# A change to a kernel

A Trainium2 kernel in raw Bass for eight cores. Each change is traced through the code before it is run; then its result is given, and at the end why.

## The inputs

From the reference program:

~~~python
kernel_name = 'mk_recurrent_d1_jaxref_2048_cb9241'
def setup_inputs(seed: int = 0):
    np.random.seed(seed)
    _w = jnp.asarray
    def _L0_attn_setup():
        import jax, jax.numpy as jnp
        import numpy as np
        B, L, DM, H, N = (4, 4096, 2048, 32, 128)
        HD = DM // H
        key = jax.random.key(seed)
        ks = jax.random.split(key, 6)
        x = jax.random.normal(ks[0], (B, L, DM), dtype=jnp.float32)
        Wx = jax.random.normal(ks[1], (DM, 2 * N + H), dtype=jnp.float32) * 0.02
        Wg = jax.random.normal(ks[2], (DM, DM), dtype=jnp.float32) * 0.02
        bg = jnp.zeros((DM,), dtype=jnp.float32)
        Wo = jax.random.normal(ks[3], (DM, DM), dtype=jnp.float32) * 0.02
        A = -1.0 + 0.1 * jax.random.normal(ks[4], (H, N), dtype=jnp.float32)
        Dp = jnp.ones((H,), dtype=jnp.float32)
        return {'x': x, 'Wx': Wx, 'Wg': Wg, 'bg': bg, 'Wo': Wo, 'A': A, 'Dp': Dp}
    _L0_attn_in = _L0_attn_setup()
    def _L0_ffn_setup():
        import jax, jax.numpy as jnp
        import numpy as np
        DIM = 2048
        INNER = 8192
        EPS_RMS = 1e-06
        EPS_Q = 1e-05
        def simple_rms_norm(x, dim):
            rms = jnp.sqrt(jnp.mean(x * x, axis=-1, keepdims=True) + EPS_RMS)
            return x / rms * dim ** (-0.5)
        def activation_quant(x):
            scale = 127.0 / jnp.clip(jnp.max(jnp.abs(x), axis=-1, keepdims=True), EPS_Q)
            return jnp.clip(jnp.round(x * scale), -128, 127) / scale
        def weight_quant(w):
            return jnp.sign(w) * jnp.mean(jnp.abs(w))
        def bit_linear(x, w, b, dim_in):
            x_norm = simple_rms_norm(x, dim_in)
            x_q = activation_quant(x_norm)
            w_q = weight_quant(w)
            return jnp.einsum('bsd,od->bso', x_q, w_q) + b
        key = jax.random.key(seed)
        k1, k2, k3, k4, k5 = jax.random.split(key, 5)
        bound1 = 1.0 / np.sqrt(DIM)
        bound2 = 1.0 / np.sqrt(INNER)
        return {'x': jax.random.normal(k1, (4, 2048, DIM), dtype=jnp.float32), 'w1': jax.random.uniform(k2, (INNER, DIM), jnp.float32, -bound1, bound1), 'b1': jax.random.uniform(k3, (INNER,), jnp.float32, -bound1, bound1), 'w2': jax.random.uniform(k4, (DIM, INNER), jnp.float32, -bound2, bound2), 'b2': jax.random.uniform(k5, (DIM,), jnp.float32, -bound2, bound2)}
    _L0_ffn_in = _L0_ffn_setup()
    _d = {
        "L0_attn_x": _L0_attn_in["x"],
        "L0_attn_Wx": _L0_attn_in["Wx"],
        "L0_attn_Wg": _L0_attn_in["Wg"],
        "L0_attn_bg": _L0_attn_in["bg"],
        "L0_attn_Wo": _L0_attn_in["Wo"],
        "L0_attn_A": _L0_attn_in["A"],
        "L0_attn_Dp": _L0_attn_in["Dp"],
        "L0_ffn_w1": _L0_ffn_in["w1"],
        "L0_ffn_b1": _L0_ffn_in["b1"],
        "L0_ffn_w2": _L0_ffn_in["w2"],
        "L0_ffn_b2": _L0_ffn_in["b2"],
    }
    _x0 = _d["L0_attn_x"]
    _d["L0_attn_x"] = jax.random.normal(jax.random.fold_in(jax.random.key(seed), 1), (4, 2048, 2048), dtype=_x0.dtype)
    del _x0
    return _d
~~~

## The kernel

This version passes the check below. Parts that the changes do not touch are left out, as marked.

~~~python
import numpy as np
import ml_dtypes
from contextlib import ExitStack
import concourse.bass as bass
import concourse.mybir as mybir
from concourse.bass_utils import run_bass_kernel_spmd
F32 = mybir.dt.float32
BF16 = mybir.dt.bfloat16
I32 = mybir.dt.int32
AF = mybir.ActivationFunctionType
ALU = mybir.AluOpType
AX = mybir.AxisListType
B_, T, D = 4, 2048, 2048
H, N, HD = 32, 128, 64
INNER = 8192
TOWN = 1024
NCORES = 8
SQD = float(np.sqrt(D))
MAGIC = 12582912.0
def build_program():
    nc = bass.Bass("TRN2", target_bir_lowering=False)
    def dram(name, shape, dt, kind="ExternalInput"):
        return nc.dram_tensor(name, shape, dt, kind=kind).ap()
# ... lines 24 to 33 left out
    w2_hbm = dram("w2blk", [64, 128, 2048], F32)
# ... lines 35 to 44 left out
    EARLY = [[(0, 0)], [(0, 1)], [(1, 0), (1, 1), (0, 2)], [(1, 2), (0, 3), (1, 3)],
             [(2, 0), (2, 1), (0, 4), (1, 4)], [(2, 2), (2, 3), (0, 5), (1, 5)],
             [(2, 4), (2, 5), (0, 6), (1, 6)], [(2, 6), (0, 7), (1, 7), (2, 7)]]
    NE = sum(len(tile) for tile in EARLY)
    GROUPS = [g for tile in EARLY for g in tile] + [(ib, t) for ib in range(3, 16) for t in range(8)]
    BLOCK_END = [max(n for n, g in enumerate(GROUPS) if g[0] == ib) + 1 for ib in range(16)]
    def early_groups(L):
        first = sum(len(g) for g in EARLY[:L])
        return range(first, first + len(EARLY[L]))
    def sign_of(n):
        return 4 * (n // 8 + 1) + (n % 8) // 2 if n % 2 == 0 and n // 8 < 15 else None
    def resum_of(n):
        return (n - 65) // 4 if n >= 65 and n % 4 == 1 else None
    def own_turn(n):
        return n - 32 if 32 <= n < 40 else None
    def other_factors_of(n):
        if n in (32, 36):
            return 8 + (n - 32) // 4
        return 10 + (n - 44) // 2 if 44 <= n < 56 and n % 2 == 0 else None
    def other_turn(n):
        return 8 + (n - 41) // 2 if 41 <= n < 56 and n % 2 else None
    def turn_of(n):
        return own_turn(n) if own_turn(n) is not None else other_turn(n)
    def proj_step(n):
        return n - 56 if 56 <= n < 60 else None
    U0 = 61
    def unit_of(n):
        return n - U0 if U0 <= n < U0 + 64 else None
    def weigh_of(n):
        return (n - U0 - 4) // 2 if n >= U0 + 4 and (n - U0) % 2 == 0 else None
    def ysum_of(n):
        return (n - U0 - 6) // 2 if n >= U0 + 6 and (n - U0) % 2 == 0 else None
# ... lines 77 to 87 left out
    ORDER2 = []
# ... lines 89 to 92 left out
    SIGNS2 = [sum(s for _, s, _ in ORDER2[:i + 1]) for i in range(len(ORDER2))]
    SUMS2 = [sum(a for _, _, a in ORDER2[:i + 1]) for i in range(len(ORDER2))]
    PLACE2 = {q: i for i, (q, sign, _) in enumerate(ORDER2) if sign}
    LAST_SUM = max(i for i in range(len(ORDER2)) if ORDER2[i][2])
    def sums_upto(q):
        return [i for i in range(PLACE2[q] + 1) if ORDER2[i][2]]
    def f2_tile_end(db, t):
        return 8 * (16 * db + 15) + t + 1 if db < 3 else 8 * 60 + 4 * (t + 1)
    with ExitStack() as ctx:
        base = nc.sbuf_base
        base = (base + 31) // 32 * 32
        def sb(name, at, cols, dt):
            return nc.alloc_sbuf_tensor_at(name, [128, cols], dt, offset=base + at)
        KB = 1024
        ls = sb("ls", 0, 48, F32)
        magic = sb("magic", 192, 1, F32)
        qsm = sb("qsm", 256, 128, F32)
        eyeb = sb("eyeb_t", 768, 128, BF16)
        At = sb("At_t", 1024, 32, F32)
        Dpc = sb("Dpc_t", 1152, 16, F32)
# ... lines 113 to 117 left out
        onesf = sb("onesf", 2688, 128, F32)
        hs = sb("hs", 3200, 24, F32)
        maskc = sb("maskc_t", 3328, 1, F32)
        pexp = sb("pexp", 3360, 2, F32)
# ... lines 122 to 142 left out
        d_t = [sb(f"d{i}", (134 + 4 * i) * KB, TOWN, F32) for i in range(6)]
        a_t = [sb("a0", 158 * KB, TOWN, F32), sb("a1", 162 * KB, TOWN, F32), sb("a2", 190 * KB, TOWN, F32)]
        yhl = sb("yhl", 194 * KB, TOWN, BF16)
        WgB = [sb("WgB0", 196 * KB, 2048, BF16), sb("WgB1", 201 * KB, 2048, BF16), sb("WgB2", 190 * KB, 2048, BF16)]
        gt = sb("gt", 134 * KB, TOWN, F32)
        sf = sb("sf", 138 * KB, TOWN, F32)
        yfB = sb("yfB", 158 * KB, 16 * TOWN, BF16)
        b1B = sb("b1B_t", 6 * KB, INNER, F32)
        row = sb("row", 102 * KB, INNER, F32)
        k2c = [sb(f"k2c{i}", (134 + 2 * i) * KB, 1024, BF16) for i in range(2)]
        sev = [sb("sev0", 138 * KB, 512, F32), sb("sev1", 140 * KB, 512, F32), sb("sev2", 4 * KB, 512, F32)]
        WoB = [sb("WoB0", 142 * KB, 16 * 512, BF16), sb("WoB1", 190 * KB, 16 * 512, BF16)]
        k2T = ([sb(f"k2T{i}", (38 + 16 * i) * KB, INNER, BF16) for i in range(4)]
               + [sb("k2T4", 158 * KB, INNER, BF16), sb("k2T5", 174 * KB, INNER, BF16),
                  sb("k2T6", 142 * KB, INNER, BF16), sb("k2T7", 190 * KB, INNER, BF16)])
        w2f = [sb(f"w2f{i}", (6 + 8 * i) * KB, 2048, F32) for i in range(3)]
        sg2 = [sb(f"sg2_{i}", at * KB, 2048, BF16) for i, at in enumerate((30, 34, 102, 106))]
        b2B = [sb(f"b2B{i}", (118 + 2 * i) * KB, 512, F32) for i in range(2)]
        al2B = sb("al2B", 3584, 128, F32)
        zb8 = [sb(f"zb8_{i}", (126 + 2 * i) * KB, 512, F32) for i in range(8)]
        zb = [sb(f"zb{i}", at * KB, 512, F32) for i, at in enumerate((110, 112, 114, 116, 122, 124))]
        sin = [sb(f"sin{i}", (126 + 2 * i) * KB, 512, F32) for i in range(4)]
        xin = [sb(f"xin{i}", (134 + 2 * i) * KB, 512, F32) for i in range(4)]
        sin8 = [sb(f"sin8_{i}", (6 + 2 * i) * KB, 512, F32) for i in range(8)]
        xin8 = [sb(f"xin8_{i}", (22 + 2 * i) * KB, 512, F32) for i in range(4)]
        pm = ctx.enter_context(nc.psum_tensor("pm", [128, 4096], F32))
        pmb = pm.bitcast(BF16)
        def S(name):
            return ctx.enter_context(nc.semaphore(name))
# ... lines 172 to 175 left out
        st, pw_done = S("ln_stat"), S("pw_done")
        magic_set, q1a_done = S("magic_set"), S("q1a_done")
        bn_done, pin_done, nb_done, mm_done = S("bn_done"), S("pin_done"), S("nb_done"), S("mm_done")
        xn_done, v_done, k1_done = S("xn_done"), S("v_done"), S("k1_done")
# ... lines 180 to 184 left out
        s1_out = [S(f"s1_out{i}") for i in range(4)]
        al_v, al_p = S("al_dve"), S("al_pe")
        wx_in, sel_in = S("wx_in"), S("sel_in")
        pB_done, pE_done, pC_done = S("pB_done"), S("pE_done"), S("pC_done")
        eB_set, e_set, hi_set, lo_set, C_set = S("eB_set"), S("e_set"), S("hi_set"), S("lo_set"), S("C_set")
        pu_done, dm_done, ln_done, ex_done, dd_done = S("pu_done"), S("dm_done"), S("ln_done"), S("ex_done"), S("dd_done")
        sc_done, yp_done, py_done = S("sc_done"), S("yp_done"), S("py_done")
        yhi_set, ylo_set = S("yhi_set"), S("ylo_set")
        wg_in = [S(f"wg_in{i}") for i in range(3)]
        pg_done, pyb_done, gt_done, sf_done, yf_done = S("pg_done"), S("pyb_done"), S("gt_done"), S("sf_done"), S("yf_done")
        b1_in = S("b1_in")
        row_in = [S(f"row_in{i}") for i in range(4)]
        z_done, ge_done, sq2_done, mx_done = S("z_done"), S("ge_done"), S("sq2_done"), S("mx_done")
        hst, pw2_done = S("row_stat"), S("pw2_done")
        q1_done, q2_done, tp_done, tev_done = S("q1_done"), S("q2_done"), S("tp_done"), S("tev_done")
        wo_in = [S(f"wo_in{i}") for i in range(2)]
        wo_done, sev_done = S("wo_done"), S("sev_done")
        s_out = [S(f"s_out{i}") for i in range(3)]
        w2_in, w2p_in = [S(f"w2_in{i}") for i in range(3)], [S(f"w2p_in{i}") for i in range(3)]
        sgn2, abs2, f2_done = S("sgn2"), S("abs2"), S("f2_done")
        ev2_dve, ev2_act = S("ev2_dve"), S("ev2_act")
        S2_out = [S(f"S2_out{i}") for i in range(8)]
        al2_v, al2_out, al2_in = S("al2_dve"), S("al2_out"), S("al2_in")
        b2_in = [S(f"b2_in{i}") for i in range(2)]
# ... lines 209 to 215 left out
        def bank(b):
            return pm[:, b * 512:(b + 1) * 512]
        def bank_bf(b):
            return pmb[:, b * 1024:(b + 1) * 1024]
        def w2_ready(i):
            first = PLACE2[48]
            if i < first:
                return w2_in[i % 3], 16 * (i // 3 + 1)
            return w2p_in[i % 3], 16 * ((i - first) // 3 + 1)
        def s_place(v):
            return sin[v % 4] if v < 24 else sin8[v - 24]
        def x_place(v):
            return xin[v % 4] if v < 24 else xin8[v - 24] if v < 28 else xin[v - 28]
        def s_ready(v):
            return (s_in[v % 4], 16 * (v // 4 + 1)) if v < 24 else (s8_in[v - 24], 16)
        def x_ready(v):
            return (xf_in[v % 4], 16 * (v // 4 + 1)) if v < 24 else (x8_in[v - 24], 16)
        def gate_banks(c):
            return pm[:, 3072:4096] if c % 2 else pm[:, 0:1024]
        def spread_banks(c):
            return pm[:, 2048:3072] if c % 2 else pm[:, 1024:2048]
        def sl_of(ib):
            return sl[ib] if ib < 4 else sl[ib % 2]
        def xl_ready(L):
            if L < 3:
                return xh_in[L], 16
            if L < 8:
                return xo_in[L % 3], 16 * (L // 3)
            return x_in[L % 2], 16 * ((L - 8) // 2 + 1)
        def x_tile(L):
            return xo[L % 3] if L < 8 else xt[L % 2]
        def normed_tile(L):
            return xno[L] if L < 8 else xnb[L % 2]
        def w1_ready(i):
            return w1_in[i % 3], 16 * (i // 3 + 1)
        def wo_of(t):
            return range((0, 10, 18, 25, 32)[min(t, 4)], (10, 18, 25, 32, 32)[min(t, 4)])
        def wo_bank(u):
            return bank((0, 1, 2, 3, 6, 7)[u % 6])
        def by_chunks(dst, i, half):
            return dst.rearrange("p (k t) -> p k t", k=16)[:, 8 * half:8 * half + 8, i * 128:(i + 1) * 128]
        def src_bank(b):
            return bank_bf(b).rearrange("p (k t) -> p k t", k=8)
        @block.sync
        def _(e):
            for i, (q, sign, summed) in enumerate(ORDER1):
                if i < 2:
                    e.dma_start(out=xo[i][:], in_=x_hbm[TOWN + i * 128:TOWN + (i + 1) * 128, :]).then_inc(xh_in[i], 16)
# ... lines 264 to 270 left out
                        e.wait_ge(resum1, RESUMS1[i - 3])
                e.dma_start(out=w1f[i % 3][:], in_=w1_hbm[q]).then_inc(w1_in[i % 3], 16)
            e.wait_ge(f1_done, 128)
            for i in range(4):
                e.wait_ge(s1_out[i], 16 * 32)
            e.dma_start(out=b1B[:], in_=b1B_hbm).then_inc(b1_in, 16)
            e.wait_ge(sgn1, 64)
            e.wait_ge(abs1, 48)
            e.wait_ge(resum1, 16)
            for t in range(8):
                for c in range(4):
                    if t >= 1:
                        e.wait_ge(q2_done, 8 * (t - 1) + 2 * c + 2)
                    e.dma_start(out=row[:, c * 2048:(c + 1) * 2048].rearrange("p (b i) -> p b i", b=4),
                                in_=S1_hbm[t, 4 * c:4 * c + 4].rearrange("b p i -> p b i")).then_inc(row_in[c], 16)
            e.wait_ge(z_done, 32)
            def b2_load(db):
                e.dma_start(out=b2B[db % 2][:], in_=b2B_hbm[:, db * 512:(db + 1) * 512]).then_inc(b2_in[db % 2], 16)
            def final_loads(v):
                db, t = v // 8, v % 8
                if v in (8, 16):
                    e.wait_ge(fz_done, v)
                    b2_load(db + 1)
                if v == 0:
                    for i in range(8):
                        e.wait_ge(S2_out[i], 16 * 3)
                if db < 3:
                    if v >= 6:
                        e.wait_ge(o_out[v % 6], 16 * (v // 6))
                    e.dma_start(out=zb[v % 6][:], in_=S2_hbm[v]).then_inc(z_in[v % 6], 16)
                    if v >= 4:
                        e.wait_ge(ms_done, v - 3)
                elif v == 24:
                    e.wait_ge(sgn2, 64)
                e.dma_start(out=s_place(v)[:], in_=s_hbm[v]).then_inc(s_ready(v)[0], 16)
                if 4 <= v < 24:
                    e.wait_ge(ax_done, v - 3)
                if v == 28:
                    e.wait_ge(ax_done, 24)
                e.dma_start(out=x_place(v)[:],
                            in_=x_hbm[TOWN + t * 128:TOWN + (t + 1) * 128, db * 512:(db + 1) * 512]
                            ).then_inc(x_ready(v)[0], 16)
            def store_out(v):
                e.wait_ge(ax_done, v + 1)
                e.dma_start(out=out_hbm[(v % 8) * 128:(v % 8 + 1) * 128, (v // 8) * 512:(v // 8 + 1) * 512],
                            in_=zb[v % 6][:]).then_inc(o_out[v % 6], 16)
            for i in range(PLACE2[48]):
                if i >= 3:
                    e.wait_ge(sgn2, SIGNS2[i - 3])
                    e.wait_ge(abs2, SUMS2[i - 3])
                e.dma_start(out=w2f[i % 3][:], in_=w2_hbm[ORDER2[i][0]]).then_inc(w2_in[i % 3], 16)
                if i == 8:
                    e.wait_ge(q2_done, 64)
                    for j in range(3):
                        e.wait_ge(s_out[j], 16 * (11, 11, 10)[j])
                    b2_load(0)
                    b2_load(1)
            for v in range(32):
                final_loads(v)
                if v >= 3:
                    store_out(v - 3)
            for v in range(29, 32):
# ... lines 333 to 336 left out
        def _(e):
            for dst, src in ((eyeb, eyeb_hbm), (At, At_hbm), (Dpc, Dpc_hbm), (bgc, bgc_hbm), (onehot, onehot_hbm)):
                e.dma_start(out=dst[:], in_=src).then_inc(const_in, 16)
            e.dma_start(out=maskc[:64], in_=maskc_hbm).then_inc(const_in, 16)
            def sign1(q):
                ib, i = q // 4, PLACE1[q]
                if q % 4 == 0 and ib >= 4:
                    e.wait_ge(f1_done, BLOCK_END[ib - 4 if ib < 6 else ib - 2])
                e.wait_ge(*w1_ready(i))
                e.activation(out=sl_of(ib)[:, (q % 4) * 2048:(q % 4 + 1) * 2048], in_=w1f[i % 3][:],
                             func=AF.Sign).then_inc(sgn1, 1)
            def resum(q):
                i = REPLACE1[q]
                e.wait_ge(*w1_ready(i))
                e.activation(out=w1f[i % 3][:], in_=w1f[i % 3][:], func=AF.Abs,
                             accum_out=aw1[:, q:q + 1]).then_inc(resum1, 1)
            def store1(n):
                ib, t = GROUPS[n]
                e.wait_ge((ev1_dve, ev1_act)[n % 2], n // 2 + 1)
                e.dma_start(out=S1_hbm[t, ib], in_=ev1[n % 4][:]).then_inc(s1_out[n % 4], 16)
            def evict1(n):
                if n % 2:
                    e.wait_ge(f1_done, n + 1)
                    if n >= 4:
                        e.wait_ge(s1_out[n % 4], 16 * (n // 4))
                    e.activation(out=ev1[n % 4][:], in_=bank(n % 4), func=AF.Copy).then_inc(ev1_act, 1)
                    store1(n - 1)
                    store1(n)
            def normed(L):
                o = 24 * (L % 2)
                e.wait_ge(nb_done, L + 1)
                if L >= 10:
                    e.wait_ge(tr_done, 2 * (L - 1))
                elif L >= 8:
                    e.wait_ge(v_done, 8)
                    e.wait_ge(xn_done, 8)
                e.activation(out=normed_tile(L)[:], in_=x_tile(L)[:], func=AF.Identity, scale=ls[:, o + 10:o + 11],
                             bias=ls[:, o + 12:o + 13]).then_inc(xn_done, 1)
            def evict_xn(L):
                if L == 0:
                    e.wait_ge(f1_done, max(BLOCK_END[2:4]))
                if L == 8:
                    e.wait_ge(tr_done, 16)
                e.wait_ge(tr_done, 2 * L + 1)
                e.activation(out=by_chunks(xnT_ow if L < 8 else xnT_ot, L % 8, 0), in_=src_bank(4),
                             func=AF.Copy).then_inc(evx_a, 1)
            for q in range(3):
                sign1(q)
            for L in range(8):
# ... lines 386 to 393 left out
                for half in range(2):
                    e.wait_ge(trk_done, 2 * L + half + 1)
                    e.activation(out=by_chunks(k1T, L, half), in_=src_bank(6 + half), func=AF.Copy).then_inc(evk, 1)
            for n in early_groups(7):
                evict1(n)
            def project(p):
# ... lines 400 to 402 left out
                if p == 0:
                    e.wait_ge(xn_done, 16)
                e.activation(out=eB[:, c0:c0 + 512], in_=bank(6), func=AF.Exp).then_inc(eB_set, 1)
                e.wait_ge(pE_done, p + 1)
                if p >= 1:
                    e.wait_ge(lo_set, p)
                if idx < 2:
                    e.activation(out=etmp[:64], in_=bank(7)[:64], func=AF.Exp, bias=maskc[:64, 0:1]).then_inc(e_set, 1)
                else:
                    e.activation(out=etmp[:64], in_=bank(7)[:64], func=AF.Exp).then_inc(e_set, 1)
            def unit(r):
                h, d, a = r // 2, d_t[r % 6], a_t[r % 3]
                e.wait_ge(dm_done, r + 1)
                e.activation(out=d[:], in_=d[:], func=AF.Ln, bias=1.0).then_inc(ln_done, 1)
                e.wait_ge(ln_done, r + 1)
                if r >= 3:
                    e.wait_ge(sc_done, r - 2)
                e.activation(out=a[:], in_=d[:], func=AF.Exp, scale=At[:, h:h + 1]).then_inc(ex_done, 1)
                e.wait_ge(ex_done, r + 1)
                e.activation(out=d[:], in_=d[:], func=AF.Square).then_inc(dd_done, 1)
            for n in range(NE, 128):
                L, p, r = other_factors_of(n), proj_step(n), unit_of(n)
# ... lines 425 to 439 left out
            for c in range(16):
                e.wait_ge(pg_done, c + 1)
                if c >= 1:
                    e.wait_ge(yf_done, c)
                e.activation(out=gt[:], in_=gate_banks(c), func=AF.Sigmoid, bias=bgc[:, c:c + 1]).then_inc(gt_done, 1)
            def wo_evict(u):
                e.wait_ge(wo_done, u + 1)
                if u >= 3:
                    e.wait_ge(s_out[u % 3], 16 * (u // 3))
                e.activation(out=sev[u % 3][:], in_=wo_bank(u), func=AF.Copy).then_inc(sev_done, 1)
                e.wait_ge(sev_done, u + 1)
                e.dma_start(out=s_hbm[u], in_=sev[u % 3][:]).then_inc(s_out[u % 3], 16)
            for t in range(8):
                us = list(wo_of(t))
                for c in range(4):
                    n = 4 * t + c
                    rc = row[:, c * 2048:(c + 1) * 2048]
                    e.wait_ge(z_done, n + 1)
                    e.activation(out=rc, in_=rc, func=AF.Gelu).then_inc(ge_done, 1)
                for c in range(4):
                    n = 4 * t + c
                    e.wait_ge(ge_done, n + 1)
                    if n >= 1:
                        e.wait_ge(sq2_done, n)
                    if c == 0 and t >= 1:
                        e.wait_ge(hst, 6 * t)
                    if c == 0 and t == 4:
                        e.wait_ge(wo_done, 32)
                    e.activation(out=k2T[t][:, 0:2048], in_=row[:, c * 2048:(c + 1) * 2048], func=AF.Square,
                                 accum_out=hs[:, c:c + 1]).then_inc(sq2_done, 1)
                if t == 7:
                    for q in range(2):
                        e.wait_ge(w2_in[q], 16)
                        e.activation(out=sg2[q][:], in_=w2f[q][:], func=AF.Sign).then_inc(sgn2, 1)
                for u in us:
                    wo_evict(u)
                if t >= 4:
                    e.wait_ge(hst, 6 * t + 6)
                    e.wait_ge(mx_done, 4 * t + 4)
                    if t == 4:
                        e.wait_ge(magic_set, 1)
                    for c in (1, 3):
                        rc = row[:, c * 2048:(c + 1) * 2048]
                        e.wait_ge(sq2_done, 4 * t + 4)
                        e.activation(out=rc, in_=rc, func=AF.Identity, scale=hs[:, 13:14],
                                     bias=magic[:, 0:1]).then_inc(q1a_done, 1)
                for p in range(8):
                    n = 8 * t + p
                    e.wait_ge(tp_done, n + 1)
                    e.activation(out=k2T[t][:, p * 1024:(p + 1) * 1024], in_=bank_bf(4 + n % 2), func=AF.Copy).then_inc(tev_done, 1)
            def silu(v):
                e.wait_ge(fz_done, v + 1)
                e.activation(out=zb[v % 6][:], in_=zb[v % 6][:], func=AF.Silu).then_inc(si_done, 1)
            for db in range(4):
                for q in range(16 * db + 3, min(64, 16 * db + 19)) if db else range(2, 19):
                    i = PLACE2[q]
                    e.wait_ge(*w2_ready(i))
                    if q < 4:
                        e.wait_ge(q2_done, 64)
                    else:
                        e.wait_ge(f2_done, 8 * (q - 3))
                    e.activation(out=sg2[q % 4][:], in_=w2f[i % 3][:], func=AF.Sign).then_inc(sgn2, 1)
                    if q >= 53:
                        for v in (2 * (q - 53), 2 * (q - 53) + 1):
                            silu(v)
                if db < 3:
                    for t in range(1, 8, 2):
                        v = 8 * db + t
# ... lines 508 to 510 left out
                        else:
                            for i in range(2):
                                e.wait_ge(s_out[i], 16 * 11)
                        e.activation(out=zb8[v % 8][:], in_=bank(t), func=AF.Copy).then_inc(ev2_act, 1)
            for v in range(22, 32):
                silu(v)
        @block.vector
        def _(e):
            ns = 0
            e.memset(onesf[:], 1.0).then_inc(ones_set, 1)
            def abs_sum1(q):
                i = PLACE1[q]
                e.wait_ge(*w1_ready(i))
                e.reduce_sum(out=aw1[:, q:q + 1], in_=w1f[i % 3][:], axis=AX.X, apply_absolute_value=True).then_inc(abs1, 1)
            def evict1(n):
                if n % 2 == 0:
                    e.wait_ge(f1_done, n + 1)
                    if n >= 4:
                        e.wait_ge(s1_out[n % 4], 16 * (n // 4))
                    e.tensor_copy(ev1[n % 4][:], bank(n % 4)).then_inc(ev1_dve, 1)
            def evict_xn(L):
                e.wait_ge(tr_done, 2 * L + 2)
                if L == 0:
                    e.wait_ge(f1_done, max(BLOCK_END[2:4]))
                e.tensor_copy(by_chunks(xnT_ow if L < 8 else xnT_ot, L % 8, 1), src_bank(5)).then_inc(evx_d, 1)
            def moments(L):
                o = 24 * (L % 2)
                e.wait_ge(*xl_ready(L))
                for j in range(4):
                    e.bn_stats(out=bnb[:, 6 * j:6 * j + 6], in_=x_tile(L)[:, j * 512:(j + 1) * 512]).then_inc(bn_done, 1)
                e.wait_ge(bn_done, 5 * L + 4)
                if L >= 2:
                    e.wait_ge(xn_done, L - 1)
                e.bn_aggr(out=ls[:, o + 4:o + 6], in_=bnb[:]).then_inc(bn_done, 1)
                e.wait_ge(bn_done, 5 * L + 5)
            for L in range(8):
                o = 24 * (L % 2)
                def c_(i, w=1):
                    return ls[:, o + i:o + i + w]
                def evict_early(halves):
                    ev = [n for n in early_groups(L - 1) if n % 2 == 0] if L else []
                    for n in ev[:1] if halves == 0 else ev[1:]:
                        evict1(n)
# ... lines 554 to 561 left out
                evict_early(0)
                e.tensor_reduce(out=c_(3), in_=x_tile(L)[:], axis=AX.X, op=ALU.min).then_inc(mm_done, 1)
                e.wait_ge(mm_done, 2 * L + 2)
                e.tensor_sub(c_(13), c_(4), c_(3)).then_inc(st, 1)
# ... lines 566 to 585 left out
                e.tensor_scalar(out=k1b[L % 2][:], in0=vq[:], scalar1=MAGIC, scalar2=MAGIC, op0=ALU.add,
                                op1=ALU.subtract).then_inc(k1_done, 1)
                evict_early(1)
            for n in early_groups(7):
                evict1(n)
            def other_factors(L):
                o = 24 * (L % 2)
                moments(L)
                e.tensor_scalar(out=ls[:, o + 7:o + 8], in0=ls[:, o + 5:o + 6], scalar1=1e-5, scalar2=None,
                                op0=ALU.add).then_inc(pin_done, 1)
            def other_bias(L):
                o = 24 * (L % 2)
                e.wait_ge(pw_done, L + 1)
                e.scalar_tensor_tensor(out=ls[:, o + 12:o + 13], in0=ls[:, o + 4:o + 5], scalar=-1.0,
                                       in1=ls[:, o + 10:o + 11], op0=ALU.mult, op1=ALU.mult).then_inc(nb_done, 1)
            def project(p):
                idx = (2, 3, 0, 1)[p]
                c0 = idx * 512
                e.wait_ge(e_set, p + 1)
                e.tensor_copy(ehl[:64, c0:c0 + 512], etmp[:64]).then_inc(hi_set, 1)
                e.wait_ge(hi_set, p + 1)
                e.tensor_sub(ehl[32:64, c0:c0 + 512], etmp[32:64], ehl[32:64, c0:c0 + 512]).then_inc(lo_set, 1)
                if idx >= 2:
                    e.wait_ge(pC_done, p + 1)
                    e.tensor_copy(Cfm[:, p * 512:(p + 1) * 512], bank(6)).then_inc(C_set, 1)
# ... lines 611 to 622 left out
            def scan(r):
                d = d_t[r % 6]
                e.wait_ge(ex_done, r + 1)
                e.wait_ge(dd_done, r + 1)
                if r % 2:
                    e.wait_ge(sc_done, r)
                e.tensor_tensor_scan(out=d[:], data0=a_t[r % 3][:], data1=d[:],
                                     initial=d_t[(r - 1) % 6][:, TOWN - 1:TOWN] if r % 2 else 0.0,
                                     op0=ALU.mult, op1=ALU.add).then_inc(sc_done, 1)
            def weigh(h):
                e.wait_ge(sc_done, 2 * h + 2)
                if h == 0:
                    e.wait_ge(C_set, 2)
                d = d_t[(2 * h + 1) % 6]
                e.tensor_mul(d[:], d[:], Cfm[:]).then_inc(yp_done, 1)
# ... lines 638 to 658 left out
            e.wait_ge(resum1, 16)
            e.reduce_sum(out=alphas[:, 82:83], in_=aw1[:, 0:64], axis=AX.X).then_inc(al_v, 1)
            e.wait_ge(py_done, 32)
            e.tensor_copy(yhl[:64], pm[:64, 3072:4096]).then_inc(yhi_set, 1)
# ... lines 663 to 674 left out
            e.tensor_scalar(out=a1col[:, 0:8], in0=qsm[:, 64:72], scalar1=bank(4)[:, 0:1],
                            scalar2=1.0 / (127.0 * INNER * D * SQD), op0=ALU.mult, op1=ALU.mult).then_inc(al_v, 1)
            e.wait_ge(al_v, 2)
            e.wait_ge(b1_in, 16)
            for t in range(8):
                for c in range(4):
                    rc = row[:, c * 2048:(c + 1) * 2048]
                    e.wait_ge(row_in[c], 16 * (t + 1))
                    e.scalar_tensor_tensor(out=rc, in0=rc, scalar=a1col[:, t:t + 1], in1=b1B[:, c * 2048:(c + 1) * 2048],
                                           op0=ALU.mult, op1=ALU.add).then_inc(z_done, 1)
                for c in range(4):
                    e.wait_ge(ge_done, 4 * t + c + 1)
                    e.reduce_max(out=hs[:, 4 + c:5 + c], in_=row[:, c * 2048:(c + 1) * 2048], axis=AX.X,
                                 apply_absolute_value=True).then_inc(mx_done, 1)
                e.wait_ge(mx_done, 4 * t + 4)
                e.reduce_max(out=hs[:, 8:9], in_=hs[:, 4:8], axis=AX.X).then_inc(hst, 1)
                e.wait_ge(sq2_done, 4 * t + 4)
                e.reduce_sum(out=hs[:, 9:10], in_=hs[:, 0:4], axis=AX.X).then_inc(hst, 1)
                e.wait_ge(hst, 6 * t + 2)
                e.tensor_scalar(out=hs[:, 11:12], in0=hs[:, 9:10], scalar1=1.0, scalar2=1e-6 * INNER,
                                op0=ALU.mult, op1=ALU.add).then_inc(hst, 1)
                e.wait_ge(pw2_done, t + 1)
                e.tensor_scalar(out=a1col[:, 8 + t:9 + t], in0=hs[:, 8:9], scalar1=hs[:, 10:11], scalar2=1e-5,
                                op0=ALU.mult, op1=ALU.max).then_inc(hst, 1)
                e.wait_ge(hst, 6 * t + 4)
                e.reciprocal(out=hs[:, 12:13], in_=a1col[:, 8 + t:9 + t]).then_inc(hst, 1)
                e.wait_ge(hst, 6 * t + 5)
                e.tensor_scalar(out=hs[:, 13:14], in0=hs[:, 12:13], scalar1=127.0, scalar2=hs[:, 10:11],
                                op0=ALU.mult, op1=ALU.mult).then_inc(hst, 1)
                e.wait_ge(hst, 6 * t + 6)
                for c in range(4):
                    rc = row[:, c * 2048:(c + 1) * 2048]
                    if t >= 4 and c % 2:
                        e.wait_ge(q1a_done, 2 * (t - 4) + c // 2 + 1)
                    else:
                        e.tensor_scalar(out=rc, in0=rc, scalar1=hs[:, 13:14], scalar2=MAGIC, op0=ALU.mult,
                                        op1=ALU.add).then_inc(q1_done, 1)
                        e.wait_ge(q1_done, 4 * t + c + 1 if t < 4 else 16 + 2 * (t - 4) + c // 2 + 1)
                    for p in range(2):
                        n = 8 * t + 2 * c + p
                        if n >= 2:
                            e.wait_ge(tp_done, n - 1)
                        e.tensor_scalar(out=k2c[p][:], in0=row[:, (2 * c + p) * 1024:(2 * c + p + 1) * 1024],
                                        scalar1=MAGIC, scalar2=None, op0=ALU.subtract).then_inc(q2_done, 1)
            done = 0
            for db in range(3):
                for i in sums_upto(16 * db + 18)[done:]:
                    q = ORDER2[i][0]
                    e.wait_ge(*w2_ready(i))
                    e.reduce_sum(out=aw1[:, 64 + q:65 + q], in_=w2f[i % 3][:], axis=AX.X,
                                 apply_absolute_value=True).then_inc(abs2, 1)
                    done += 1
                if db == 2:
                    e.wait_ge(abs2, 64)
                    e.reduce_sum(out=alphas[:, 81:82], in_=aw1[:, 64:128], axis=AX.X).then_inc(al2_v, 1)
                for t in range(0, 8, 2):
# ... lines 731 to 734 left out
                    else:
                        for i in range(2):
                            e.wait_ge(s_out[i], 16 * 11)
                    e.tensor_copy(zb8[v % 8][:], bank(t)).then_inc(ev2_dve, 1)
            e.wait_ge(al2_in, 16)
# ... lines 740 to 744 left out
            def times_s(v):
                e.wait_ge(si_done, v + 1)
                e.wait_ge(*s_ready(v))
                e.tensor_mul(zb[v % 6][:], zb[v % 6][:], s_place(v)[:]).then_inc(ms_done, 1)
            def plus_x(v):
                e.wait_ge(ms_done, v + 1)
                e.wait_ge(*x_ready(v))
                e.tensor_add(zb[v % 6][:], zb[v % 6][:], x_place(v)[:]).then_inc(ax_done, 1)
# ... lines 753 to 772 left out
        def _(e):
# ... lines 774 to 785 left out
            def turn(L):
                e.wait_ge(xn_done, L + 1)
                for half in range(2):
                    if L >= 1:
                        e.wait_ge((evx_a, evx_d)[half], L)
                    for k in range(8 * half, 8 * half + 8):
                        m = e.transpose(bank_bf(4 + half)[:, (k % 8) * 128:(k % 8 + 1) * 128],
                                        normed_tile(L)[:, k * 128:(k + 1) * 128], eyeb[:])
                    m.then_inc(tr_done, 1)
# ... lines 795 to 806 left out
            def project(p):
# ... lines 808 to 815 left out
                else:
                    e.wait_ge(C_set, min(p, 2))
                    e.wait_ge(eB_set, p)
                    e.wait_ge(e_set, p)
# ... lines 820 to 840 left out
            def y_sum(h):
                if h == 0:
                    e.wait_ge(eB_set, 4)
                    e.wait_ge(e_set, 4)
                e.wait_ge(yp_done, h + 1)
                for tc in range(2):
                    m = e.matmul(bank(6 + tc)[:64], onehot[:, 31 - h:95 - h],
                                 d_t[(2 * h + 1) % 6][:, tc * 512:(tc + 1) * 512], start=(h == 0), stop=(h == H - 1))
                m.then_inc(py_done, 1)
# ... lines 850 to 888 left out
            e.wait_ge(sf_done, 16)
            e.wait_ge(al_v, 1)
            e.wait_ge(ones_set, 1)
            e.matmul(bank(4)[:, 0:1], onesf[:], alphas[:, 82:83], start=True, stop=True).then_inc(al_p, 1)
            def wo_group(u):
                db, t = u // 8, u % 8
                if u == 0:
                    e.wait_ge(ev1_dve, 64)
                    e.wait_ge(ev1_act, 64)
                if u == 0:
                    e.wait_ge(yf_done, 16)
                if t == 0:
                    e.wait_ge(wo_in[db % 2], 16 * (db // 2 + 1))
                if u >= 6:
                    e.wait_ge(sev_done, u - 5)
                for k in range(16):
                    m = e.matmul(wo_bank(u), yfB[:, k * TOWN + t * 128:k * TOWN + (t + 1) * 128],
                                 WoB[db % 2][:, k * 512:(k + 1) * 512], start=(k == 0), stop=(k == 15))
                m.then_inc(wo_done, 1)
            for t in range(8):
                for u in wo_of(t):
                    wo_group(u)
                for p in range(8):
                    n = 8 * t + p
                    e.wait_ge(q2_done, n + 1)
                    if n >= 2:
                        e.wait_ge(tev_done, n - 1)
                    if n == 0:
                        e.wait_ge(al_v, 2)
                    for k in range(8):
                        m = e.transpose(bank_bf(4 + n % 2)[:, k * 128:(k + 1) * 128], k2c[p % 2][:, k * 128:(k + 1) * 128], eyeb[:])
                    m.then_inc(tp_done, 1)
            def group2(q, t):
                db, g = q // 16, q % 16
                if q == 0:
                    e.wait_ge(tev_done, 64)
                    e.wait_ge(sev_done, 32)
                elif g == 0:
                    e.wait_ge((ev2_dve, ev2_act)[t % 2], 4 * (db - 1) + t // 2 + 1)
                for c in range(4):
                    ic = 4 * g + c
                    m = e.matmul(bank(t), k2T[t][:, ic * 128:(ic + 1) * 128], sg2[q % 4][:, c * 512:(c + 1) * 512],
                                 start=(ic == 0), stop=(ic == 63))
                m.then_inc(f2_done, 1)
            for q in range(60):
                e.wait_ge(sgn2, q + 1)
                for t in range(8):
                    group2(q, t)
            e.wait_ge(sgn2, 64)
            for t in range(8):
                for q in range(60, 64):
                    group2(q, t)
        @block.gpsimd
        def _(e):
            def x_load(L):
                r0 = TOWN + L * 128 if L < 8 else (L - 8) * 128
                e.dma_start(out=x_tile(L)[:], in_=x_hbm[r0:r0 + 128, :]).then_inc(xl_ready(L)[0], 16)
            e.memset(pexp[:], -0.5).then_inc(exp_set, 1)
            e.memset(magic[:], MAGIC).then_inc(magic_set, 1)
            for L in range(16):
                o = 24 * (L % 2)
# ... lines 950 to 955 left out
                e.tensor_tensor(out=ls[:, o + 10:o + 10 + w], in0=ls[:, o + 7:o + 7 + w], in1=pexp[:, 0:w],
                                op=ALU.pow).then_inc(pw_done, 1)
                if 1 <= L <= 8 and L != 6:
                    e.wait_ge(v_done, L)
                    e.wait_ge(xn_done, L)
# ... lines 961 to 972 left out
            def wg_load(c):
                e.dma_start(out=WgB[c % 3][:], in_=Wg_hbm[c]).then_inc(wg_in[c % 3], 16)
# ... lines 975 to 978 left out
            wg_load(2)
            def wo_load(db):
                if db >= 2:
                    e.wait_ge(wo_done, 8 * (db - 1))
                e.dma_start(out=WoB[db % 2].rearrange("p (k c) -> p k c", k=16),
                            in_=Wo_hbm[:, db * 512:(db + 1) * 512].rearrange("(k p) c -> p k c", p=128)
                            ).then_inc(wo_in[db % 2], 16)
            for c in range(3, 16):
                e.wait_ge(pg_done, c - 2)
                wg_load(c)
                if c == 6:
                    e.wait_ge(py_done, 32)
                    wo_load(0)
            e.wait_ge(pg_done, 16)
            e.wait_ge(pyb_done, 16)
            wo_load(1)
            wo_load(2)
            for t in range(8):
                e.wait_ge(hst, 6 * t + 3)
                if t >= 1:
                    e.wait_ge(pw2_done, t)
                e.tensor_tensor(out=hs[:, 10:11], in0=hs[:, 11:12], in1=pexp[:, 0:1], op=ALU.pow).then_inc(pw2_done, 1)
                if t == 0:
                    wo_load(3)
            def spill(db):
                for t in range(8):
                    v = 8 * db + t
                    e.wait_ge((ev2_dve, ev2_act)[t % 2], 4 * db + t // 2 + 1)
                    e.dma_start(out=S2_hbm[v], in_=zb8[v % 8][:]).then_inc(S2_out[v % 8], 16)
            def w2_load(i):
                e.wait_ge(sgn2, SIGNS2[i - 3])
                e.wait_ge(abs2, SUMS2[i - 3])
                e.dma_start(out=w2f[i % 3][:], in_=w2_hbm[ORDER2[i][0]]).then_inc(w2p_in[i % 3], 16)
            spill(0)
            spill(1)
            for q in range(48, 51):
                w2_load(PLACE2[q])
            e.wait_ge(al2_v, 1)
            e.dma_start(out=al2_hbm.rearrange("o p -> p o"), in_=alphas[:, 81:82]).then_inc(al2_out, 16)
# ... lines 1018 to 1020 left out
            for q in range(51, 64):
                w2_load(PLACE2[q])
    return nc
def host_inputs(full):
# ... lines 1025 to 1032 left out
    A = np.asarray(full["L0_attn_A"], np.float32)
# ... lines 1034 to 1058 left out
    eyeb = np.eye(128).astype(ml_dtypes.bfloat16)
# ... lines 1060 to 1074 left out
def assemble(results):
    out = np.empty((B_, T, D), np.float32)
    for c in range(NCORES):
        b, gg = c // 2, c % 2
        out[b, gg * TOWN:(gg + 1) * TOWN, :] = results[c]["out"]
    return out
def kernel(**inputs):
    in_maps = host_inputs(inputs)
    nc = build_program()
    res = run_bass_kernel_spmd(nc, in_maps, core_ids=list(range(NCORES)))
    return assemble(res.results)
~~~

## The check

Each version is built for the chip and then run in the instruction-level simulator with its race detector on. The run must end, and the outputs must be finite and agree with the reference within bounds. A version can fail by a data race, a semaphore race, a deadlock, NaN or inf, wrong values, a read of memory that it has not written, or a refusal by the build. The simulator fills memory that was never written with NaN and refuses most reads of bytes that still belong to an earlier tile.

## Change 1, to the kernel above

~~~diff
--- before.py
+++ after.py
@@ -149,7 +149,7 @@
         yfB = sb("yfB", 158 * KB, 16 * TOWN, BF16)
         b1B = sb("b1B_t", 6 * KB, INNER, F32)
         row = sb("row", 102 * KB, INNER, F32)
-        k2c = [sb(f"k2c{i}", (134 + 2 * i) * KB, 1024, BF16) for i in range(2)]
+        k2s = [sb(f"k2s{i}", at * KB, 2048, BF16) for i, at in enumerate((134, 138, 102, 106))]
         sev = [sb("sev0", 138 * KB, 512, F32), sb("sev1", 140 * KB, 512, F32), sb("sev2", 4 * KB, 512, F32)]
         WoB = [sb("WoB0", 142 * KB, 16 * 512, BF16), sb("WoB1", 190 * KB, 16 * 512, BF16)]
         k2T = ([sb(f"k2T{i}", (38 + 16 * i) * KB, INNER, BF16) for i in range(4)]
@@ -196,7 +196,7 @@
         row_in = [S(f"row_in{i}") for i in range(4)]
         z_done, ge_done, sq2_done, mx_done = S("z_done"), S("ge_done"), S("sq2_done"), S("mx_done")
         hst, pw2_done = S("row_stat"), S("pw2_done")
-        q1_done, q2_done, tp_done, tev_done = S("q1_done"), S("q2_done"), S("tp_done"), S("tev_done")
+        q1_done, q2_done, k2T_in = S("q1_done"), S("q2_done"), S("k2T_in")
         wo_in = [S(f"wo_in{i}") for i in range(2)]
         wo_done, sev_done = S("wo_done"), S("sev_done")
         s_out = [S(f"s_out{i}") for i in range(3)]
@@ -230,6 +230,10 @@
             return (s_in[v % 4], 16 * (v // 4 + 1)) if v < 24 else (s8_in[v - 24], 16)
         def x_ready(v):
             return (xf_in[v % 4], 16 * (v // 4 + 1)) if v < 24 else (x8_in[v - 24], 16)
+        def k2_place(t, c):
+            if t == 7:
+                return k2s[c][:]
+            return k2T[(1, 2, 3, 6, 5, 6, 7)[t]][:, c * 2048:(c + 1) * 2048]
         def gate_banks(c):
             return pm[:, 3072:4096] if c % 2 else pm[:, 0:1024]
         def spread_banks(c):
@@ -249,7 +253,7 @@
         def w1_ready(i):
             return w1_in[i % 3], 16 * (i // 3 + 1)
         def wo_of(t):
-            return range((0, 10, 18, 25, 32)[min(t, 4)], (10, 18, 25, 32, 32)[min(t, 4)])
+            return range(8 * min(t, 4), 8 * min(t + 1, 4))
         def wo_bank(u):
             return bank((0, 1, 2, 3, 6, 7)[u % 6])
         def by_chunks(dst, i, half):
@@ -277,13 +281,27 @@
             e.wait_ge(sgn1, 64)
             e.wait_ge(abs1, 48)
             e.wait_ge(resum1, 16)
+            def turn_rows(t, c):
+                if c == 0 and t >= 1:
+                    e.wait_ge(k2T_in, 16 * 4 * t)
+                if t == 4 and c == 0:
+                    e.wait_ge(wo_done, 32)
+                e.wait_ge(q2_done, 4 * t + c + 1)
+                e.dma_start_transpose(out=k2T[t].rearrange("p (k r) -> p k r", r=128)[:, 16 * c:16 * c + 16, :],
+                                      in_=k2_place(t, c)).then_inc(k2T_in, 16)
             for t in range(8):
                 for c in range(4):
                     if t >= 1:
-                        e.wait_ge(q2_done, 8 * (t - 1) + 2 * c + 2)
+                        e.wait_ge(q2_done, 4 * (t - 1) + c + 1)
                     e.dma_start(out=row[:, c * 2048:(c + 1) * 2048].rearrange("p (b i) -> p b i", b=4),
                                 in_=S1_hbm[t, 4 * c:4 * c + 4].rearrange("b p i -> p b i")).then_inc(row_in[c], 16)
+                    if t >= 1:
+                        turn_rows(t - 1, c)
             e.wait_ge(z_done, 32)
+            for i in range(3):
+                e.dma_start(out=w2f[i][:], in_=w2_hbm[ORDER2[i][0]]).then_inc(w2_in[i], 16)
+            for c in range(4):
+                turn_rows(7, c)
             def b2_load(db):
                 e.dma_start(out=b2B[db % 2][:], in_=b2B_hbm[:, db * 512:(db + 1) * 512]).then_inc(b2_in[db % 2], 16)
             def final_loads(v):
@@ -314,13 +332,12 @@
                 e.wait_ge(ax_done, v + 1)
                 e.dma_start(out=out_hbm[(v % 8) * 128:(v % 8 + 1) * 128, (v // 8) * 512:(v // 8 + 1) * 512],
                             in_=zb[v % 6][:]).then_inc(o_out[v % 6], 16)
-            for i in range(PLACE2[48]):
-                if i >= 3:
-                    e.wait_ge(sgn2, SIGNS2[i - 3])
-                    e.wait_ge(abs2, SUMS2[i - 3])
+            for i in range(3, PLACE2[48]):
+                e.wait_ge(sgn2, SIGNS2[i - 3])
+                e.wait_ge(abs2, SUMS2[i - 3])
                 e.dma_start(out=w2f[i % 3][:], in_=w2_hbm[ORDER2[i][0]]).then_inc(w2_in[i % 3], 16)
                 if i == 8:
-                    e.wait_ge(q2_done, 64)
+                    e.wait_ge(q2_done, 32)
                     for j in range(3):
                         e.wait_ge(s_out[j], 16 * (11, 11, 10)[j])
                     b2_load(0)
@@ -456,6 +473,9 @@
                     rc = row[:, c * 2048:(c + 1) * 2048]
                     e.wait_ge(z_done, n + 1)
                     e.activation(out=rc, in_=rc, func=AF.Gelu).then_inc(ge_done, 1)
+                    if 1 <= t < 4 and c % 2:
+                        for u in us[c - 1:c + 1]:
+                            wo_evict(u)
                 for c in range(4):
                     n = 4 * t + c
                     e.wait_ge(ge_done, n + 1)
@@ -463,30 +483,23 @@
                         e.wait_ge(sq2_done, n)
                     if c == 0 and t >= 1:
                         e.wait_ge(hst, 6 * t)
-                    if c == 0 and t == 4:
-                        e.wait_ge(wo_done, 32)
-                    e.activation(out=k2T[t][:, 0:2048], in_=row[:, c * 2048:(c + 1) * 2048], func=AF.Square,
+                    e.activation(out=k2s[0][:], in_=row[:, c * 2048:(c + 1) * 2048], func=AF.Square,
                                  accum_out=hs[:, c:c + 1]).then_inc(sq2_done, 1)
                 if t == 7:
                     for q in range(2):
                         e.wait_ge(w2_in[q], 16)
                         e.activation(out=sg2[q][:], in_=w2f[q][:], func=AF.Sign).then_inc(sgn2, 1)
-                for u in us:
+                e.wait_ge(hst, 6 * t + 6)
+                e.wait_ge(mx_done, 4 * t + 4)
+                if t == 0:
+                    e.wait_ge(magic_set, 1)
+                for c in (1, 3):
+                    rc = row[:, c * 2048:(c + 1) * 2048]
+                    e.wait_ge(sq2_done, 4 * t + 4)
+                    e.activation(out=rc, in_=rc, func=AF.Identity, scale=hs[:, 13:14],
+                                 bias=magic[:, 0:1]).then_inc(q1a_done, 1)
+                for u in us if t == 0 else us[4:]:
                     wo_evict(u)
-                if t >= 4:
-                    e.wait_ge(hst, 6 * t + 6)
-                    e.wait_ge(mx_done, 4 * t + 4)
-                    if t == 4:
-                        e.wait_ge(magic_set, 1)
-                    for c in (1, 3):
-                        rc = row[:, c * 2048:(c + 1) * 2048]
-                        e.wait_ge(sq2_done, 4 * t + 4)
-                        e.activation(out=rc, in_=rc, func=AF.Identity, scale=hs[:, 13:14],
-                                     bias=magic[:, 0:1]).then_inc(q1a_done, 1)
-                for p in range(8):
-                    n = 8 * t + p
-                    e.wait_ge(tp_done, n + 1)
-                    e.activation(out=k2T[t][:, p * 1024:(p + 1) * 1024], in_=bank_bf(4 + n % 2), func=AF.Copy).then_inc(tev_done, 1)
             def silu(v):
                 e.wait_ge(fz_done, v + 1)
                 e.activation(out=zb[v % 6][:], in_=zb[v % 6][:], func=AF.Silu).then_inc(si_done, 1)
@@ -495,7 +508,7 @@
                     i = PLACE2[q]
                     e.wait_ge(*w2_ready(i))
                     if q < 4:
-                        e.wait_ge(q2_done, 64)
+                        e.wait_ge(k2T_in, 16 * 32)
                     else:
                         e.wait_ge(f2_done, 8 * (q - 3))
                     e.activation(out=sg2[q % 4][:], in_=w2f[i % 3][:], func=AF.Sign).then_inc(sgn2, 1)
@@ -704,18 +717,27 @@
                 e.wait_ge(hst, 6 * t + 6)
                 for c in range(4):
                     rc = row[:, c * 2048:(c + 1) * 2048]
-                    if t >= 4 and c % 2:
-                        e.wait_ge(q1a_done, 2 * (t - 4) + c // 2 + 1)
+                    if c % 2:
+                        e.wait_ge(q1a_done, 2 * t + c // 2 + 1)
                     else:
                         e.tensor_scalar(out=rc, in0=rc, scalar1=hs[:, 13:14], scalar2=MAGIC, op0=ALU.mult,
                                         op1=ALU.add).then_inc(q1_done, 1)
-                        e.wait_ge(q1_done, 4 * t + c + 1 if t < 4 else 16 + 2 * (t - 4) + c // 2 + 1)
-                    for p in range(2):
-                        n = 8 * t + 2 * c + p
-                        if n >= 2:
-                            e.wait_ge(tp_done, n - 1)
-                        e.tensor_scalar(out=k2c[p][:], in0=row[:, (2 * c + p) * 1024:(2 * c + p + 1) * 1024],
-                                        scalar1=MAGIC, scalar2=None, op0=ALU.subtract).then_inc(q2_done, 1)
+                        e.wait_ge(q1_done, 2 * t + c // 2 + 1)
+                    if c == 0 and t == 3:
+                        e.wait_ge(wo_done, 24)
+                    if c == 0 and t == 4:
+                        e.wait_ge(wo_done, 32)
+                    if c == 0 and t == 5:
+                        e.wait_ge(k2T_in, 16 * 16)
+                    if c == 0 and t == 6:
+                        e.wait_ge(wo_done, 32)
+                    if c == 0 and t == 7:
+                        for j in range(3):
+                            e.wait_ge(s_out[j], 16 * (11, 11, 10)[j])
+                    if c == 2 and t == 7:
+                        e.wait_ge(q2_done, 29)
+                    e.tensor_scalar(out=k2_place(t, c), in0=rc, scalar1=MAGIC, scalar2=None,
+                                    op0=ALU.subtract).then_inc(q2_done, 1)
             done = 0
             for db in range(3):
                 for i in sums_upto(16 * db + 18)[done:]:
@@ -905,24 +927,14 @@
                     m = e.matmul(wo_bank(u), yfB[:, k * TOWN + t * 128:k * TOWN + (t + 1) * 128],
                                  WoB[db % 2][:, k * 512:(k + 1) * 512], start=(k == 0), stop=(k == 15))
                 m.then_inc(wo_done, 1)
-            for t in range(8):
-                for u in wo_of(t):
-                    wo_group(u)
-                for p in range(8):
-                    n = 8 * t + p
-                    e.wait_ge(q2_done, n + 1)
-                    if n >= 2:
-                        e.wait_ge(tev_done, n - 1)
-                    if n == 0:
-                        e.wait_ge(al_v, 2)
-                    for k in range(8):
-                        m = e.transpose(bank_bf(4 + n % 2)[:, k * 128:(k + 1) * 128], k2c[p % 2][:, k * 128:(k + 1) * 128], eyeb[:])
-                    m.then_inc(tp_done, 1)
+            for u in range(32):
+                wo_group(u)
             def group2(q, t):
                 db, g = q // 16, q % 16
                 if q == 0:
-                    e.wait_ge(tev_done, 64)
+                    e.wait_ge(k2T_in, 16 * 32)
                     e.wait_ge(sev_done, 32)
+                    e.wait_ge(al_v, 2)
                 elif g == 0:
                     e.wait_ge((ev2_dve, ev2_act)[t % 2], 4 * (db - 1) + t // 2 + 1)
                 for c in range(4):
~~~

### Trace

1. The diff, in order.
- `k2c` (two tiles, 1024 wide) becomes `k2s`: four 4 KiB tiles at 134, 138, 102 and 106 KB.
- `tp_done` and `tev_done` go; `k2T_in` arrives.
- `k2_place(t, c)` names the staging place: k2T[1], [2], [3], [6], [5], [6], [7] for t = 0..6, then `k2s[c]`.
- `wo_of(t)` becomes 8 groups each for t = 0..3, then none.
- Sync queue: `turn_rows` transposes by DMA into k2T[t]; the row-reload waits are recounted; the first three w2 loads move ahead of the last transposes.
- ACT: two pairs of `wo_evict` go into the Gelu loop for t = 1..3; Square writes `k2s[0]`; the odd-chunk Identity runs for every t and now stands before the remaining `wo_evict` calls; the PSUM copies go.
- ACT's later sign wait is on `k2T_in` 512.
- DVE: one subtract per chunk, with new waits.
- PE: all 32 `wo_group` calls run in a row; `group2` waits on `k2T_in` and `al_v`.

2. Staging space. `k2s[0]` is 134–138 KB and takes Square's discarded output. Do DVE's t = 7 write there and Square collide? DVE passes `e.wait_ge(sq2_done, 4 * t + 4)` first, so no. `k2s[1]` at 138–142 covers sev0 and sev1; DVE at t = 7 waits for all s_out stores (11, 11, 10). `k2s[2]` and `k2s[3]` cover row chunk 0 (102–110); the wait `q2_done` 29 is 4·7+1, so chunk 0 of t = 7 has been read. Closed.

3. k2T reuse. At t = 0 DVE stages in k2T1 and the transpose fills k2T0. At t = 1 the transpose fills k2T1, which the t = 0 transposes read; `e.wait_ge(k2T_in, 16 * 4 * t)` gives 64, all four. At t = 3 staging is in k2T6 (142–158, WoB0) after `wo_done` 24; WoB0 held db 0 and 2, groups up to 23. At t = 4 staging in k2T5 (yfB) waits for 32, and so does the sync queue before it fills k2T4. At t = 5 k2T6 is staged again after `k2T_in` 256, the 16 transposes of t = 0..3. At t = 6 k2T7 (WoB1) follows 32. At t = 7 the destination k2T7 waits for 448, the 28 before. All ordered.

4. Does `k2T_in`, shared by several transposes, let a wait pass too early? The Trainium skill's DMA page warns that two DMAs in flight on one semaphore can fill each other's count. Here each wait asks for every transpose up to the end of a row tile, and the next is issued only after `turn_rows(t, 0)` passes the same count, so the full total is needed. All transposes are on one queue, which that page counts as one stream.

5. Row reload: `q2_done` 4(t-1)+c+1 is the subtract of chunk c in the previous t. Trip t = 1, c = 0 needs 1; trip t = 7, c = 3 needs 28. It matches one increment per chunk. The DVE counts also fit: `q1a_done` 2t + c//2 + 1 is two per t, and `q1_done` likewise.

6. Shape of the transpose: input [128, 2048] BF16, output 16 blocks of 128 by 128, 2-byte, into SBUF, from sync. These fit the skill page's constraints; the builder's handling of the 3-D output cannot be settled from the lines.

7. Now the moved `wo_evict` calls. Question: can the first evictions still happen before anything that needs them? For t = 0 on ACT: the Gelu loop's evictions need `1 <= t < 4`, so none. Four Squares follow. Then comes `e.wait_ge(hst, 6 * t + 6)`, that is hst 6, then `mx_done` 4, `magic_set` and two Identity instructions, and only then `for u in us if t == 0 else us[4:]`. So sev_done is 0 until hst reaches 6.

8. What produces hst 6? DVE at t = 0: reduce_max gives 1, reduce_sum 2, the tensor_scalar into hs 11 gives 3. Then `e.wait_ge(pw2_done, t + 1)` asks for 1, and only afterwards do the 4th, 5th and 6th increments come. So hst stays at 3 until GpSimd's pow.

9. What precedes the pow on GpSimd? The order is `wo_load(1)`, `wo_load(2)`, then the t loop with `e.wait_ge(hst, 6 * t + 3)` and the pow that increments `pw2_done`. `wo_load(2)` has db ≥ 2 and so runs `e.wait_ge(wo_done, 8 * (db - 1))`, which is 8. The GpSimd queue waits there in program order.

10. What produces wo_done 8? PE `wo_group(u)` for u = 0..5 runs freely into six banks and gives wo_done 6. For u = 6, `e.wait_ge(sev_done, u - 5)` asks for 1; u = 7 asks for 2. `sev_done` is incremented only in ACT's `wo_evict`. So wo_done stops at 6.

11. The circle: ACT waits for hst 6; DVE, at hst 3, waits for pw2_done 1; GpSimd waits for wo_done 8; PE, at wo_done 6, waits for sev_done 1; sev_done needs ACT past its wait. Does some other line break it? Another increment of `hst`, `pw2_done` or `sev_done` appears in none of the printed lines. In the version before, ACT ran `for u in us: wo_evict(u)` with ten groups directly after the Squares, ahead of any hst wait (that wait stood under `if t >= 4`). That order supplied sev_done 2, and the change removed it for t = 0.

12. The same kind of circle at t = 1: `wo_load(3)` needs wo_done 16, u = 15 needs sev_done 10; the evictions of u = 8 and 9 in the Gelu loop at c = 1 precede the hst wait, so that later place would be sound. Of the row tiles that have groups to evict, only t = 0 lacks such an early eviction.

13. Weighing. The memory reuse and the recounted waits close. The ring of four engines at t = 0 holds on every schedule, since each link is a wait in program order with exact counts, and it is met before the first transpose is issued. A build refusal of the transpose operand is only possible. The forecast is a deadlock at the first row tile.

Verdict before the run: it deadlocks (chance of passing: 3 in 100).

### Result

The version deadlocked.

~~~text
DeadlockException: Deadlock detected!
simulate(): machine quiescent with 5 timeline(s) still parked — deadlock:
  Core 0: DVE waits for PL, PL waits for PE, PE waits for ACT, ACT waits for DVE.
  Core 0: DVE is stuck at I-4205 (EventSemaphore, just before kernel.py:710): pw2_done (Sem180) is 0 and must be >= 1. PL I-11677 (TensorTensor, kernel.py:1012) would add 1, but comes 3 instructions after I-11674, where PL is stuck; 7 more instructions would add to it.
  Core 0: PL is stuck at I-11674 (EventSemaphore, just before kernel.py:995): wo_done (Sem186) is 6 and must be >= 8. PE I-8960 (Matmult, kernel.py:927) would add 1, but comes 16 instructions after I-8944, where PE is stuck; 25 more instructions would add to it.
  Core 0: PE is stuck at I-8944 (EventSemaphore, just before kernel.py:927): sev_done (Sem187) is 0 and must be >= 1. ACT I-2279 (Activation, kernel.py:466) would add 1, but comes 8 instructions after I-2271, where ACT is stuck; 31 more instructions would add to it.
  Core 0: ACT is stuck at I-2271 (EventSemaphore, just after kernel.py:486): row_stat (Sem179) is 3 and must be >= 6. DVE I-4206 (TensorScalarPtr, kernel.py:710) would add 1, but comes 1 instruction after I-4205, where DVE is stuck; 44 more instructions would add to it.
  Core 0: SP is stuck at I-454 (EventSemaphore, just before kernel.py:296): q2_done (Sem182) is 0 and must be >= 1. DVE I-4214 (TensorScalarPtr, kernel.py:739) would add 1, but comes 9 instructions after I-4205, where DVE is stuck; 31 more instructions would add to it.
~~~

## Trying a fix

Steps 7 to 11 found this ring: row_stat 3 of 6 on ACT, pw2_done 0 of 1 on DVE, wo_done 6 of 8 on PL, sev_done 0 of 1 on PE. The repair tried here supplies sev_done 2 before ACT's row_stat wait; later row tiles already evict early enough.

~~~diff
--- before.py
+++ after.py
@@ -490,4 +490,7 @@
                         e.wait_ge(w2_in[q], 16)
                         e.activation(out=sg2[q][:], in_=w2f[q][:], func=AF.Sign).then_inc(sgn2, 1)
+                if t == 0:
+                    for u in us[:4]:
+                        wo_evict(u)
                 e.wait_ge(hst, 6 * t + 6)
                 e.wait_ge(mx_done, 4 * t + 4)
@@ -499,5 +502,5 @@
                     e.activation(out=rc, in_=rc, func=AF.Identity, scale=hs[:, 13:14],
                                  bias=magic[:, 0:1]).then_inc(q1a_done, 1)
-                for u in us if t == 0 else us[4:]:
+                for u in us[4:]:
                     wo_evict(u)
             def silu(v):
~~~

Four early evictions need only wo_done 4 and give sev_done 4, so PE reaches wo_done 8 and wo_load(2) and the pow follow. At t = 1, sev_done 12 precedes the hst wait, while wo_load(3) needs 10. Each group is still evicted once. The deadlock hid the DMA transposes and DVE's staging writes: the transposes' output layout, or a left-out reader of the space those writes take, could still fail. The visible counts close, so a pass is likely. Chance of passing: 80 in 100.

The patched version passed the check.

The run confirms that the ring was the only fault the check met, and that the transposes and staging writes which the deadlock hid pass; the patched version was not run on a chip. The patch cures the fault by an order the queues need. It gives up a small part of the change: at t = 0 the two Identity instructions stand behind four evictions. That two would suffice follows from the counts, untested.

## Why change 1 failed

The rule comes from the code and the message: each queue stops at its own wait, so what an engine must supply to the others has to stand ahead of any wait of its own that cannot be met without that supply. Before the change, ACT's `for u in us: wo_evict(u)` gave ten groups directly after the Squares, with no `hst` wait ahead of them at t = 0. A chip would hang too, since the Trainium skill's page on debugging hangs gives unsatisfiable semaphore waits as a cause (not run).

The trace in hindsight. The forecast was right, and by the true cause. Steps 7 to 11 decide it. Step 6 left open whether the builder takes the 3-D transpose output; both versions were built and the patched version passed with it, so that doubt is settled. The passes of steps 2 to 5 agree with the patched version, which leaves those lines alone. Step 12's view that the later place is sound also held in the run: the patched version keeps `wo_load(3)` directly after the first pow, and leaves the evictions of t = 1 as the change placed them.

To carry over. When a change moves an engine's evictions behind a new wait, follow that wait through every queue, including a load that stands ahead of the needed instruction, and check that it does not come back to those evictions.
